# A change to a kernel

A Trainium2 kernel in raw Bass. Each change is traced through the code before it is run; then its result is given, and at the end why.

## The inputs

From the reference program:

~~~python
kernel_name = 'mk_seq_postln_d2_jaxref_r8_99eb1a'
~~~

The reference program's inputs, by name, type and shape:

~~~text
L0_attn_x: float32 [2, 1024, 128]
L0_attn_Wq: float32 [512, 128]
L0_attn_Wk: float32 [512, 128]
L0_attn_Wv: float32 [1024, 128]
L0_attn_Wg: float32 [1024, 128]
L0_attn_Wo: float32 [128, 1024]
L0_attn_gn_weight: float32 [1024]
L0_attn_gn_bias: float32 [1024]
L0_ffn_norm1_w: float32 [128]
L0_ffn_norm2_w: float32 [128]
L0_ffn_Wq: float32 [128, 128]
L0_ffn_Wdkv: float32 [64, 128]
L0_ffn_Wuk: float32 [128, 64]
L0_ffn_Wuv: float32 [128, 64]
L0_ffn_Wo: float32 [128, 128]
L0_ffn_ln_g: float32 [64]
L0_ffn_ln_b: float32 [64]
L0_ffn_gate_w: float32 [4, 128]
L0_ffn_gate_b: float32 [4]
L0_ffn_W1: float32 [4, 512, 128]
L0_ffn_b1: float32 [4, 512]
L0_ffn_W2: float32 [4, 128, 512]
L0_ffn_b2: float32 [4, 128]
L1_attn_Wq: float32 [128, 128]
L1_attn_bq: float32 [128]
L1_attn_Wk: float32 [128, 128]
L1_attn_bk: float32 [128]
L1_attn_Wv: float32 [128, 128]
L1_attn_bv: float32 [128]
L1_attn_Wo: float32 [128, 128]
L1_ffn_weight: float32 [128, 128]
~~~

## The kernel

This version passes the check below. Parts that the changes do not touch are left out, as marked.

~~~python
from contextlib import ExitStack
from itertools import accumulate
import concourse.bass as bass
from concourse import mybir
import numpy as np
F32 = mybir.dt.float32
BF16 = mybir.dt.bfloat16
I32 = mybir.dt.int32
U32 = mybir.dt.uint32
ALU = mybir.AluOpType
ACT = mybir.ActivationFunctionType
AX = mybir.AxisListType
P = 128
B, T = 2, 1024
NT = T // P
NTILE = B * NT
RH, RD, RV = 8, 64, 128
AH, AD = 16, 8
HG = 4
NG = AH // HG
NS = 3
# ... lines 22 to 25 left out
PARTS = 3
AROWS = 64
SROWS = PARTS * PARTS * AD
# ... lines 29 to 33 left out
QSCALE = AD ** -0.5
C = 512
QT = C // P
# ... lines 37 to 39 left out
W1S = 4
# ... lines 41 to 139 left out
        self.tensor, self.words, self.at, self.most = tensor, words, 0, 0
# ... lines 141 to 154 left out
def build(nc, d, out, phases=5):
    ctx = ExitStack()
    with ctx:
        words = 52000
        A = Arena(ctx.enter_context(nc.sbuf_tensor("arena", [P, words], F32)), words)
        PS = ctx.enter_context(nc.psum_tensor("banks", [P, 8, 512], F32))
        def sem(name):
            return ctx.enter_context(nc.semaphore(name))
# ... lines 163 to 166 left out
        q_dram = nc.dram_tensor("q_parts", [2, B, P, PARTS, T], BF16, kind="Internal").ap()
        q2_dram = nc.dram_tensor("q_two_parts", [2, B, P, 2, T], BF16, kind="Internal").ap()
        k_dram = nc.dram_tensor("k_parts", [2, B, 2, P, PARTS, T], BF16, kind="Internal").ap()
        xs_dram = [nc.dram_tensor(f"sorted_rows_{b}", [SORTED * P, P], F32, kind="Internal").ap() for b in range(B)]
        ys_dram = [nc.dram_tensor(f"expert_rows_{b}", [SORTED * P, P], F32, kind="Internal").ap() for b in range(B)]
# ... lines 172 to 178 left out
        newt = A.tile(2, 16)
        rstd = A.tile(16)
        epst = A.tile(2)
        sq = A.tile(P)
        xss, xrr = A.tile(NTILE), A.tile(NTILE)
# ... lines 184 to 204 left out
        on = A.tile(RH, P)
# ... lines 206 to 209 left out
        A.at = common_end
        slot = 3 * HG * T // 2
        slot_at = [common_end + k * slot for k in (0, 2, 1)]
        Qs, Ks, Qo, Ko = ([None] * NS for _ in range(4))
        for k in range(NS):
            A.at = slot_at[k]
            Qs[k], Ks[k] = A.tile(2, HG, C, dtype=BF16), A.tile(HG, T, dtype=BF16)
            Qo[k], Ko[k] = A.tile(2, HG // 2, C, dtype=BF16), A.tile(HG // 2, T, dtype=BF16)
            assert A.at == slot_at[k] + slot
        A.at = common_end + NS * slot
# ... lines 220 to 239 left out
        at = A.at
        A.at = turned_at
# ... lines 242 to 244 left out
        A.at = at
# ... lines 246 to 255 left out
        A.at = table_at
        w1 = [A.tile(HID) for _ in range(W1S)]
        A.at = latent_at
# ... lines 259 to 261 left out
        A.at = hn_at
# ... lines 263 to 265 left out
        A.at = yg_at
        yg = A.tile(NT, P)
        A.at = b2_at
        b2, w2 = A.tile(NE * P), A.tile(NE * EM, P)
        assert A.at <= b2_at + 4 * (PARTS * C // 2)
        A.at = pick_at
# ... lines 272 to 289 left out
        A.at = slot_at[1]
# ... lines 291 to 318 left out
        def chain(eng, s):
            def link(ins):
                counts[s.name] = counts.get(s.name, 0) + 1
                ins.then_inc(s, 1)
                eng.wait_ge(s, counts[s.name])
            return link
        def barrier(eng, n):
            eng.drain().then_inc(phase_end, 1)
            eng.wait_ge(phase_end, 5 * n)
        def rsqrt(eng, link, y, v, tmp, fused=True):
            link(eng.tensor_scalar(y.bitcast(I32), v.bitcast(I32), -0.5, RSQRT_SEED, ALU.mult, ALU.add))
            for k in range(3):
                if fused:
                    link(eng.scalar_tensor_tensor(out=tmp, in0=y, scalar=-0.5, in1=y, op0=ALU.mult, op1=ALU.mult))
                    link(eng.tensor_tensor(tmp, tmp, v, ALU.mult))
                    ins = eng.scalar_tensor_tensor(out=y, in0=tmp, scalar=1.5, in1=y, op0=ALU.add, op1=ALU.mult)
                    if k < 2:
                        link(ins)
                    continue
                link(eng.tensor_tensor(tmp, y, y, ALU.mult))
                link(eng.tensor_tensor(tmp, tmp, v, ALU.mult))
                link(eng.tensor_scalar(tmp, tmp, -0.5, 1.5, ALU.mult, ALU.add))
                ins = eng.tensor_tensor(y, y, tmp, ALU.mult)
# ... lines 342 to 347 stand in the diff
            return a.unsqueeze(2).to_broadcast([P, n, w])
        def statistics(v_, link, lo, hi):
            for i in range(lo, hi):
                ins = v_.bn_stats(stats[:, i, :], X[:, i, :])
            link(ins)
            for i in range(lo, hi):
                ins = v_.bn_aggr(mv[:, i, :], stats[:, i, :])
            link(ins)
        def layer_norm(dve, link, eps, lo=0, hi=NTILE):
            v_ = nc.vector
            link(v_.tensor_scalar(rstd[:, lo:hi], mv[:, lo:hi, 1], eps, None, ALU.add))
            link(rsqrt(v_, link, newt[:, 1, lo:hi], rstd[:, lo:hi], newt[:, 0, lo:hi]))
            for i in range(lo, hi):
                ins = v_.tensor_scalar(X[:, i, :], X[:, i, :], mv[:, i, 0:1], newt[:, 1, i:i + 1],
                                       ALU.subtract, ALU.mult)
            return ins
        def squares_of_x(act, link, b):
            act.wait_ge(x_ready, b + 1)
            for i in range(b * NT, (b + 1) * NT):
                ins = nc.scalar.activation(sq, X[:, i, :], ACT.Square, accum_out=xss[:, i:i + 1])
# ... lines 368 to 507 left out
        def _(dve):
# ... lines 509 to 511 left out
            for n in range(-1, NTILE + 2):
                this = 0 <= n < NTILE
                i = n - 1
                if 0 <= i < NTILE:
                    dve.wait_ge(o_squared, i + 1)
                    ready(dve, o_rstd, i)
                    v_.tensor_reduce(gvar, osq, AX.X, ALU.add).then_inc(var_summed, 1)
                if n + 1 < NTILE:
# ... lines 520 to 533 left out
                    v_.tensor_tensor(rot[(n + 1) % 2][:, 512:1024], rc[:, 512:1024], rs[:, 512:1024],
                                     ALU.add).then_inc(k_rotated, 1)
# ... lines 536 to 557 left out
                if this:
# ... lines 559 to 561 left out
                    elif n % NT < NT - 1:
                        dve.wait_ge(state_dec, n + 1)
                        v_.tensor_tensor(state[n % 2], stdec, bank(6), ALU.add).then_inc(state_ready, 1)
                    else:
                        v_.memset(epst[:, 0:1], 0.0).then_inc(state_ready, 1)
                i = n - 2
                if 0 <= i < NTILE:
                    dve.wait_ge(y_done, i + 1)
                    v_.tensor_tensor(X[:, i, :], bank(7)[:, 0:P], X[:, i, :], ALU.add).then_inc(y_added, 1)
# ... lines 571 to 582 left out
        def _(pool):
            g_ = nc.gpsimd
            link = chain(pool, pool_step)
            pool.wait_ge(load["qk"], 80)
            for n in range(-1, NTILE + 1):
                if 0 <= n < NTILE:
# ... lines 589 to 591 left out
                    if n % NT:
                        g_.tensor_tensor(stdec, state[(n - 1) % 2], gchunk, ALU.mult).then_inc(state_dec, 1)
                    else:
                        g_.memset(stdec[:, 0:1], 0.0).then_inc(state_dec, 1)
                i = n - 1
                if 0 <= i < NTILE:
# ... lines 598 to 600 left out
                    rsqrt(g_, link, grs, gvar, gnt[:, 0, :], fused=False).then_inc(o_rstd, 1)
# ... lines 602 to 613 left out
        def _(act):
# ... lines 615 to 621 left out
            for n in range(NTILE + 2):
# ... lines 623 to 635 left out
                if 0 <= i < NTILE:
                    act.wait_ge(onT_done, i + 1)
                    ready(act, u_ready, i)
                    for s in range(RH):
                        ins = s_.activation(ga[:, s, :], bank(4 + s // 4)[:, (s % 4) * P:(s % 4 + 1) * P],
                                            ACT.Identity, scale=gn[:, 0, s:s + 1], bias=gn[:, 1, s:s + 1])
# ... lines 642 to 655 left out
        load_w1s = [sem(f"load_w1_{z}") for z in range(W1S)]
        load4, load5 = sem("load_biased"), sem("load_ternary")
        u_squared, x2_ready = sem("u_squared"), sem("x2_ready")
        KINDS = ("normed", "turned", "turned_copied", "q_made", "lat_made", "lat_normed", "lat_turned",
                 "lat_copied", "k_made", "v_made", "v_kept", "q_rot_done", "q_full", "q_part0", "q_rem",
                 "q_part1", "q_part2", "k_rot_done", "k_full", "k_part0", "k_rem", "k_part1", "k_part2")
        pj = {k: sem("p_" + k) for k in KINDS}
        part_stored = [[sem(f"{w}_parts_stored_{c}") for c in range(2)] for w in "qk"]
# ... lines 664 to 669 stand in the diff
        score_done, exp_done, av_done = sem("score_done"), sem("exp_done"), sem("av_done")
        o_copied, mx_ready, m_split = sem("o_copied"), sem("mx_ready"), sem("m_split")
        e_picked, e_placed, e_steered, e_biased = (sem("e_" + k) for k in ("picked", "placed", "steered", "biased"))
        e_sorted = [sem(f"e_sorted_{b}") for b in range(B)]
        xs_loaded = [sem(f"sorted_loaded_{b}") for b in range(B)]
        ys_stored = [sem(f"expert_rows_stored_{b}") for b in range(B)]
        ys_back = [sem(f"expert_rows_back_{h}") for h in range(2)]
        x_summed, x_statted, x_rooted, x1_ready = (sem("x_" + k) for k in ("summed", "statted", "rooted", "scaled"))
        BLOCKS = 2 * B * NG
# ... lines 679 to 686 stand in the diff
        def tiles(m):
            return QT if m < BLOCKS and m % 2 == 0 else NT
        def first_unit(m):
            return sum(tiles(k) for k in range(m))
        us = [(m, j) for m in range(MS) for j in range(tiles(m))]
        NU = len(us)
        CROSS = first_unit(BLOCKS)
        def maxima_of(m, j):
            c = m % 2
            return (j, 0) if tiles(m) == QT else (QT * c + j // 2, j % 2)
        def queries(m, kt):
            c = m % 2
            return (c * C if m >= BLOCKS else max(kt * P, c * C)), (c + 1) * C
        def scanned(u):
            if u < CROSS:
# ... lines 702 to 726 stand in the diff
            for u in range(NU):
                scans.setdefault(scanned(u), []).append(u)
            for m in range(MS):
                end = first_unit(m + 1)
                after.setdefault(scanned(end - 1) + 1, []).append(("M", m))
                after.setdefault(end + 1 + O_LAG, []).append(("O", m))
                if m // 2 % NG == NG - 1:
                    bc = (m // 2 // NG, m % 2)
                    after.setdefault(end + 1 + N_LAG, []).append(("N", bc))
                    after.setdefault(end + 1 + Y_LAG, []).append(("Y", bc))
            for b in range(B):
                for step, e in experts_of(b):
                    after.setdefault(step, []).append(e)
            for step, e in ((-10, ("L", 0)), (-10, ("L", 1)), (-9, ("W", 0)), (-8, ("T", 0)), (-7, ("T", 1)),
# ... lines 741 to 746 stand in the diff
                    if 0 <= s < NU:
                        seq.append(("S", (s, h)))
                    if h % 2 == 0:
                        seq += [("A", (u, x)) for u in scans.get(s, [])[h // 2:h // 2 + 1] for x in range(HG // 2)]
                if 0 < s <= NU:
                    seq.append(("V", s - 1))
                seq += after.get(s, [])
            return seq + [("L", 3), ("T", 3), ("R", 2), ("P", 3), ("R", 3)]
        RINGED = "A M O N Y W T P H G C x h y D k q v".split()
        BY_ACT, BY_BOTH = "H x k".split(), "h"
        ring = [e for e in order() if e[0] in RINGED]
        place = {e: r for r, e in enumerate(ring)}
        by_dve = list(accumulate(int(e[0] not in BY_ACT) for e in ring))
        by_act = list(accumulate(int(e[0] in BY_ACT or e[0] in BY_BOTH) for e in ring))
        def emptied(eng, r):
            if ring[r][0] not in BY_ACT:
                eng.wait_ge(ring_dve, by_dve[r])
            if ring[r][0] in BY_ACT or ring[r][0] in BY_BOTH:
                eng.wait_ge(ring_act, by_act[r])
        def taken(eng, kind, k):
            emptied(eng, place[kind, k])
        def parted(eng, kind, m):
            eng.wait_ge(pj[kind], B * 2 + m + 1)
        def scored(m):
            return HG * first_unit(m + 1)
        def rows_of(b, i):
            return slice(i * P, (i + 1) * P)
        def attention():
# ... lines 775 to 777 left out
            def _(sp):
                def store_parts(l, b):
                    for c in range(2):
                        cols = slice(c * C, (c + 1) * C)
                        item = l * 4 + 2 * b + c
                        sp.wait_ge(pj["q_part2"], item + 1)
                        sp.dma_start(q_dram[l, b, :, :, cols], parts[0][c]).then_inc(part_stored[0][c], 16)
                        sp.dma_start(q2_dram[l, b, :, :, cols], parts[0][c][:, 0:2, :]) \
                          .then_inc(part_stored[0][c], 16)
                        sp.wait_ge(pj["k_part2"], item + 1)
                        sp.dma_start(k2_dram[l, b, :, :, cols], parts[1][c][:, 0:2, :]) \
                          .then_inc(part_stored[1][c], 16)
                        for m in range(1, PARTS):
                            sp.dma_start(k_dram[l, b, m - 1, :, 0:PARTS - m, cols], parts[1][c][:, m:PARTS, :]) \
                              .then_inc(part_stored[1][c], 16)
                            sp.dma_start(k_dram[l, b, m - 1, :, PARTS - m:PARTS, cols], parts[1][c][:, 0:m, :]) \
                              .then_inc(part_stored[1][c], 16)
                    for w in range(2):
                        for c in range(2):
                            sp.wait_ge(part_stored[w][c], 16 * PART_DMAS[w] * (l * B + b + 1))
                def load_stack(n, part):
                    l, b, g, k = n // (B * NG), n // NG % B, n % NG, n % NS
# ... lines 800 to 806 stand in the diff
                    q_two = q2_dram[l, b].rearrange(three, d=AD)
                    q_last = q_dram[l, b, :, PARTS - 1, :].rearrange(one, d=AD)
                    k_two = k2_dram[l, b].rearrange(three, d=AD)
                    k_last = k_dram[l, b, 0, :, 1, :].rearrange(one, d=AD)
# ... lines 811 to 825 stand in the diff
                            lo, hi = 24 * (m - 1), 24 * m
                            sp.dma_start(Ks[k][lo:hi], k_three[:, every, :]).then_inc(stack[k], 16)
                            sp.dma_start(Ko[k][AROWS + lo:AROWS + hi], k_three[:, odd, :]) \
                              .then_inc(stack[k], 16)
                        sp.dma_start(Ks[k][48:AROWS], k_two[:, every, :]).then_inc(stack[k], 16)
                        sp.dma_start(Ko[k][AROWS + 48:2 * AROWS], k_two[:, odd, :]).then_inc(stack[k], 16)
                        sp.dma_start(Ks[k][AROWS:SROWS], k_last[:, every, :]).then_inc(stack[k], 16)
                def load_picks_of(b):
                    sp.dma_start(b2, d["e_b2"].to_broadcast([P, NE * P])) \
                      .then_inc(load_picks, 16)
                    sp.dma_start(gateb, d["e_gateb"].to_broadcast([P, NE])).then_inc(load_picks, 16)
                    sp.dma_start(steps, d["c_steps"].to_broadcast([P, NT + SORTED + 1])).then_inc(load_picks, 16)
                    sp.dma_start(b1, d["e_b1"]).then_inc(load_picks, 16)
                    sp.dma_start(w2, d["e_w2"]).then_inc(load_picks, 16)
                def load_sorted(b):
                    sp.wait_ge(e_sorted[b], 16 * NT)
                    sp.dma_start(xs[b], xs_dram[b].rearrange("(i p) o -> p i o", p=P)).then_inc(xs_loaded[b], 16)
                def load_steer(b):
                    sp.wait_ge(e_steered, b + 1)
                    _, values = nc.values_load_multi_w_load_instructions(
                        whose_i[0:1, 0, :], (mybir.EngineType.SP,), min_val=0, max_val=(NE - 1) * HID,
                        skip_runtime_bounds_check_because="a count of at most 3 of 3 comparisons, times 512")
                    return values
                def load_w1(b, i, steer):
                    z = b * SORTED + i
                    if z >= W1S:
                        sp.wait_ge(ring_full, place["h", divmod(z - W1S, SORTED)] + 1)
                    sp.dma_start(w1[z % W1S], d["e_w1"][:, bass.ds(steer[i], HID)]).then_inc(load_w1s[z % W1S], 16)
                def store_rows(b, steer):
                    back = ys_dram[b].rearrange("(i p) o -> p i o", p=P)
                    for g in GROUPS:
                        for i in g:
                            if i + W1S < SORTED:
                                load_w1(b, i + W1S, steer)
# ... lines 860 to 872 stand in the diff
                load_picks_of(0)
# ... lines 874 to 915 stand in the diff
                        part = [nmp[k % 2][:, i, :] for i in range(PARTS)]
                        taken(pool, "M", k)
                        link(g_.tensor_copy(part[1], nm1))
                        g_.tensor_tensor(part[2], nm1, part[1], ALU.subtract).then_inc(m_split, 1)
                        pool.wait_ge(m_split, k + 1)
                        if n >= NS:
                            pool.wait_ge(score_done, scored(k - 2 * NS))
                        for i in range(PARTS):
                            row = Qs[n % NS][SROWS + i:SROWS + i + 1, c].rearrange("o h (j q) -> o (h j) q", q=P)
# ... lines 925 to 933 stand in the diff
                        pool.wait_ge(xs_cleared, 16 * B)
                        for t in range(NT):
                            g_.indirect_dma_start(xs_dram[k], bass.IndirectOffsetOnAxis(slot_i[:, t:t + 1], 0),
                                                  hn[:, t, :], None).then_inc(e_sorted[k], 16)
                    elif kind == "base":
                        t = slice(k * NT, (k + 1) * NT)
                        link(g_.tensor_tensor(U[:, t, :], X[:, t, :], U[:, t, :], ALU.add))
                    elif kind == "back":
                        pool.wait_ge(ys_stored[k], 16 * len(GROUPS))
                        for t in range(NT):
                            g_.indirect_dma_start(yg[:, t, :], None, ys_dram[k],
# ... lines 945 to 947 left out
                        g_.memset(pads[:, :, 0:1], 1.0)
                        g_.memset(pads[:, :, 1:VW - AD], 0.0).then_inc(padded, 1)
                    elif kind == "sum":
                        for c in range(2):
                            t = slice(k * NT + QT * c, k * NT + QT * (c + 1))
                            pool.wait_ge(ys_back[c], 16 * QT * (k + 1))
                            g_.tensor_tensor(X[:, t, :], U[:, t, :], yg[:, QT * c:QT * (c + 1), :], ALU.add) \
                              .then_inc(x_summed, 1)
                    elif kind == "root":
# ... lines 957 to 963 stand in the diff
                            parted(pool, "k_part1", k - 2)
                        g_.tensor_tensor(rem[1][k % 2], kq[1][k % 2], parts[1][k % 2][:, 0, :],
                                         ALU.subtract).then_inc(pj["k_rem"], 1)
                    elif kind == "k_part2":
                        parted(pool, "k_part1", k)
                        g_.tensor_tensor(parts[1][k % 2][:, 2, :], rem[1][k % 2], parts[1][k % 2][:, 1, :],
                                         ALU.subtract).then_inc(pj["k_part2"], 1)
                pool.wait_ge(load5, 16)
                g_.memset(ones, 1.0).then_inc(t_ones, 1)
            @block.tensor
            def _(pe):
# ... lines 975 to 977 left out
                steer = [None] * B
                why = "a count of at most 3 of 3 comparisons, times 512"
                for kind, k in order():
# ... lines 981 to 983 left out
                        if r >= len(RING):
                            emptied(pe, r - len(RING))
                    if kind == "A":
                        u, x = k
                        m, j = us[u]
# ... lines 989 to 996 stand in the diff
                        corner = not causal and (qt, kc) in ((0, 1), (NT - 1, 0))
                        first = ring_bank(r)
                        qc, qo = qt // QT, qt % QT * P
                        nc.tensor.matmul(bank(first)[:, 0:hi - lo], Qs[k_][0:AROWS, qc, 2 * x, qo:qo + P],
                                         Ks[k_][0:AROWS, 2 * x, lo:hi], start=True, stop=not (diag or corner))
                        ins = nc.tensor.matmul(bank(first + 1)[:, 0:hi - lo],
                                               Qo[k_][AROWS:2 * AROWS, qc, x, qo:qo + P],
                                               Ko[k_][AROWS:2 * AROWS, x, lo:hi],
                                               start=True, stop=not (diag or corner))
                        o = qt * P - lo if diag else (384 if qt == 0 else 0)
                        terms = ((0, 2), (1, 3)) if diag else (((4, 5),) if qt == 0 else ((6, 7),)) if corner else ()
                        for z, (one, two) in enumerate(terms):
                            for par in range(2):
                                rows = slice(AROWS * par, AROWS * (par + 1))
                                ins = nc.tensor.matmul(bank(first + par)[:, o:o + P], masks[rows, one, :],
                                                       masks[rows, two, :], start=False, stop=z == len(terms) - 1)
# ... lines 1013 to 1016 left out
                    elif kind == "S":
# ... lines 1018 to 1020 left out
                        if h == 0 and kt == 0:
                            if s == 0:
                                pe.wait_ge(ones_loaded, 16 * NS * 3)
                            pe.wait_ge(mrow[m % 2], PARTS * 16 * (m // 2 + 1))
                        q = HG * s + h
                        bq = bank(q % SCORES)
                        ready(pe, exp_done, q - SCORES + 1)
                        lo, hi = queries(m, kt)
                        o = lo - c * C
                        diag = m < BLOCKS and kt // QT == c
                        rows = MROWS if m < BLOCKS else MROWS + 2
                        ins = nc.tensor.matmul(bq[:, o:C], Ks[n % NS][0:rows, h, kt * P:(kt + 1) * P],
                                               Qs[n % NS][0:rows, c, h, o:C], start=True, stop=not diag)
                        if diag:
                            ins = nc.tensor.matmul(bq[:, o:o + P], identb, masks[:, 8, :], start=False, stop=True)
                        ins.then_inc(score_done, 1)
                    elif kind == "V":
                        m, kt = us[k]
                        n, c = divmod(m, 2)
                        b, g = divmod(n % (B * NG), NG)
                        pe.wait_ge(exp_done, HG * (k + 1))
# ... lines 1042 to 1046 left out
                        lo, hi = queries(m, kt)
# ... lines 1048 to 1104 left out
                    elif kind == "h":
# ... lines 1106 to 1112 left out
                        pe.wait_ge(load_w1s[u % W1S], 16 * (u // W1S + 1))
# ... lines 1114 to 1137 left out
                    elif kind == "v":
                        taken(pe, "D", k)
# ... lines 1140 to 1152 left out
                    elif kind == "P":
                        pe.wait_ge(t_quant, 1)
                        taken(pe, "T", k)
# ... lines 1156 to 1160 left out
            def _(act):
                link = chain(act, act_step)
                s_ = nc.scalar
                for kind, k in order():
                    if kind == "S":
                        s, h = k
                        m, kt = us[s]
                        q = HG * s + h
                        lo, hi = queries(m, kt)
                        o = lo - m % 2 * C
                        if h == 0:
                            ready(act, av_done, s - PROBS + 1)
                        act.wait_ge(score_done, q + 1)
                        s_.activation(Pr[s % PROBS][:, h, o:C], bank(q % SCORES)[:, o:C], ACT.Exp).then_inc(exp_done, 1)
                    elif kind == "W":
                        act.wait_ge(load5, 16)
                        s_.activation(twp, tw, ACT.Abs, accum_out=tsum).then_inc(t_abs, 1)
                    elif kind == "V":
                        m, kt = us[k]
                        if kt == tiles(m) - 1:
                            act.wait_ge(av_done, k + 1)
# ... lines 1182 to 1197 stand in the diff
                        act.wait_ge(load_gate, 32)
                        s_.activation(h2T[:, k[1] * C:(k[1] + 1) * C], bank(ring_bank(r)), ACT.Copy,
                                      scale=enorm[:, 1:2]).then_inc(ring_act, 1)
                    elif kind == "x":
                        b, g = k
                        r = place[kind, k]
                        act.wait_ge(ring_full, r + 1)
                        w = len(GROUPS[g]) * P
                        s_.activation(hsT[b][:, g * C:g * C + w], bank(ring_bank(r))[:, 0:w], ACT.Copy,
                                      scale=enorm[:, 1:2]).then_inc(ring_act, 1)
                    elif kind == "h":
# ... lines 1209 to 1212 left out
                        for z in range(EM // 2):
                            cols = slice(z * P, (z + 1) * P)
                            ins = s_.activation(hid[b][i % 2][:, cols], bank(ring_bank(r))[:, cols], ACT.Relu,
                                                bias=b1_of[:, i, z:z + 1])
                        ins.then_inc(ring_act, 1)
                    elif kind == "k":
                        r = place[kind, k]
                        act.wait_ge(ring_full, r + 1)
                        if k >= 2:
                            parted(act, "k_rem", k - 2)
                        s_.activation(kq[1][k % 2], bank(ring_bank(r)), ACT.Identity, bias=bqk[:, 1:2]) \
                          .then_inc(ring_act, 1)
                    elif kind in ("k_part0", "q_part0"):
                        w = "qk".index(kind[0])
                        taken(act, kind[0], k)
                        stored_wait(act, 1, w, k)
                        s_.activation(parts[w][k % 2][:, 0, :], kq[w][k % 2], ACT.Copy).then_inc(pj[kind], 1)
                    elif kind in ("k_part1", "q_part1"):
# ... lines 1231 to 1234 left out
            def _(dve):
                v_ = nc.vector
                link = chain(dve, dve_step)
                steer = [None] * B
                for kind, k in order():
# ... lines 1240 to 1243 left out
                    if kind == "A":
# ... lines 1245 to 1251 left out
                        if x == HG // 2 - 1 and j == tiles(m) - 1:
                            taken(dve, "A", k)
                            one, two = (mx[m % 2][:, kc, :] for kc in range(2))
                            if tiles(m) == QT:
                                two = one
                            v_.tensor_tensor(one, one, two, ALU.max).then_inc(mx_ready, 1)
                    elif kind == "M":
                        ready(dve, mrow[k % 2], PARTS * 16 * (k // 2))
                        row = bk[0:MAXIMA, 0:P]
                        part = [nmp[k % 2][:, i, :] for i in range(PARTS)]
# ... lines 1262 to 1265 left out
                    elif kind == "O":
# ... lines 1267 to 1274 left out
                        taken(dve, "O", k)
                    elif kind == "N":
                        b, c = k
                        v_.tensor_copy(OT[:, c * C:(c + 1) * C], bk).then_inc(ring_dve, 1)
                    elif kind == "Y":
                        b, c = k
                        t = slice(b % B * NT + QT * c, b % B * NT + QT * (c + 1))
                        y = bk.rearrange("p (t e) -> p t e", t=QT)
                        v_.tensor_tensor((U if b < B else X)[:, t, :], y, X[:, t, :], ALU.add).then_inc(ring_dve, 1)
                    elif kind == "G":
                        dve.wait_ge(load_picks, 80 * (k + 1))
                        v_.tensor_tensor(logit, bk[:, 0:NT * NE].rearrange("p (i e) -> p i e", e=NE),
                                         gateb.unsqueeze(1).to_broadcast([P, NT, NE]), ALU.add).then_inc(ring_dve, 1)
                        taken(dve, "G", k)
# ... lines 1289 to 1292 left out
                        link(v_.tensor_scalar(left, hot[:, :, 0], -1.0, 1.0, ALU.mult, ALU.add))
# ... lines 1294 to 1298 left out
                    elif kind == "C":
                        ranks = bk[:, 0:(NT + 1) * NE].rearrange("p (t e) -> p t e", e=NE)
                        sizes, cnt = steps[:, 0:NT], ranks[:, NT, :]
                        link(v_.tensor_tensor(over, spread(cnt, NE, NT),
                                              sizes.unsqueeze(1).to_broadcast([P, NE, NT]), ALU.is_gt))
                        link(v_.tensor_reduce(need, over, AX.X, ALU.add))
                        for e in range(1, NE):
                            link(v_.tensor_tensor(start[:, e:e + 1], start[:, e - 1:e], need[:, e - 1:e], ALU.add))
                        v_.scalar_tensor_tensor(out=rank, in0=start.unsqueeze(1).to_broadcast([P, NT, NE]),
                                                scalar=float(P), in1=ranks[:, 0:NT, :],
                                                op0=ALU.mult, op1=ALU.add).then_inc(ring_dve, 1)
                        taken(dve, "C", k)
                        link(v_.tensor_tensor(rank, rank, hot, ALU.mult))
                        link(v_.tensor_reduce(slot_f, rank, AX.X, ALU.add))
                        v_.tensor_copy(slot_i, slot_f).then_inc(e_placed, 1)
                    elif kind == "steer":
                        number = steps[:, NT:NT + SORTED + 1]
                        link(v_.tensor_tensor(past, spread(number, SORTED + 1, NE - 1),
                                              start[:, 1:NE].unsqueeze(1).to_broadcast([P, SORTED + 1, NE - 1]),
                                              ALU.is_ge))
# ... lines 1319 to 1324 stand in the diff
                                in1=b1[:, e * EM:(e + 1) * EM].unsqueeze(1).to_broadcast([P, SORTED + 1, EM]),
                                op0=ALU.is_equal, op1=ALU.mult))
                            if e:
                                ins = v_.tensor_tensor(b1_of, b1_of, pick1, ALU.add)
                                if e < NE - 1:
                                    link(ins)
                        ins.then_inc(e_biased, 1)
                    elif kind == "h":
                        b, i = k
                        dve.wait_ge(e_biased, b + 1)
                        for z in range(EM // 2, EM):
                            cols = slice(z * P, (z + 1) * P)
                            ins = v_.tensor_scalar(hid[b][i % 2][:, cols], bank(ring_bank(r) + 1)[:, cols], b1_of[:, i, z:z + 1], 0.0,
                                                   ALU.add, ALU.max)
                        ins.then_inc(ring_dve, 1)
                    elif kind == "y":
                        b, i = k
                        if i == 0:
                            dve.wait_ge(e_steered, b + 1)
                            _, steer[b] = nc.values_load_multi_w_load_instructions(
                                whose_i[0:1, 1, :], (mybir.EngineType.DVE,), min_val=0, max_val=(NE - 1) * P,
                                skip_runtime_bounds_check_because="a count of at most 3 of 3 comparisons, times 128")
                        v_.tensor_tensor(xs[b][:, i, :], bk[:, 0:P], b2[:, bass.ds(steer[b][i], P)],
                                         ALU.add).then_inc(ring_dve, 1)
                    elif kind == "stat":
# ... lines 1350 to 1357 left out
                    elif kind == "scale":
                        dve.wait_ge(x_rooted, k + 1)
                        for i in range(k * NT, (k + 1) * NT):
                            ins = v_.tensor_scalar(X[:, i, :], X[:, i, :], mv[:, i, 0:1], newt[:, 1, i:i + 1],
                                                   ALU.subtract, ALU.mult)
                        ins.then_inc(x1_ready, 1)
                    elif kind == "D":
                        v_.tensor_copy(hT1[k % 2], bk).then_inc(ring_dve, 1)
                    elif kind == "q":
                        if k >= 2:
                            parted(dve, "q_part0", k - 2)
                        v_.tensor_scalar(kq[0][k % 2], bk, bqk[:, 0:1], QSCALE, ALU.add, ALU.mult).then_inc(ring_dve, 1)
                    elif kind == "q_rem":
# ... lines 1371 to 1373 left out
                        v_.tensor_tensor(rem[0][k % 2], kq[0][k % 2], parts[0][k % 2][:, 0, :],
                                         ALU.subtract).then_inc(pj["q_rem"], 1)
                    elif kind == "q_part2":
                        parted(dve, "q_part1", k)
                        v_.tensor_tensor(parts[0][k % 2][:, 2, :], rem[0][k % 2], parts[0][k % 2][:, 1, :],
                                         ALU.subtract).then_inc(pj["q_part2"], 1)
                    elif kind == "v":
                        b, c = divmod(k, 2)
                        v_.tensor_tensor(V[:, b, 4 * c:4 * c + 4, :, 0:AD],
                                         bk.rearrange("p (t h e) -> p t h e", t=4, e=AD),
                                         bv.rearrange("p (h e) -> p h e", e=AD).unsqueeze(1)
                                         .to_broadcast([P, 4, AH, AD]), ALU.add).then_inc(ring_dve, 1)
# ... lines 1386 to 1400 left out
                    elif kind == "R":
                        taken(dve, "P", k)
                        lo, hi = k * QT, (k + 1) * QT
                        statistics(v_, link, lo, hi)
                        link(v_.tensor_scalar(rstd[:, lo:hi], mv[:, lo:hi, 1], 1e-5, None, ALU.add))
                        rsqrt(v_, link, newt[:, 1, lo:hi], rstd[:, lo:hi], newt[:, 0, lo:hi]).then_inc(t_rstd, 1)
# ... lines 1407 to 1431 left out
        def projector(eng):
            def wait(kind, m):
                if m >= 0:
                    eng.wait_ge(pj[kind], m + 1)
# ... lines 1436 to 1438 left out
        def stored_wait(eng, layer, w, m):
            if layer * 4 + m >= 2:
                eng.wait_ge(part_stored[w][m % 2], 16 * PART_DMAS[w] * (layer * B + m // 2))
        def first_part(eng, wait, made, layer, w, m):
            x = "qk"[w]
            wait(x + "_full", m)
            stored_wait(eng, layer, w, m)
# ... lines 1446 to 1473 left out
        def latent_projections():
# ... lines 1475 to 1478 left out
            def _(pool):
                g_ = nc.gpsimd
                wait, made = projector(pool)
                pad_values(pool)
                for kind, m in schedule():
# ... lines 1484 to 1489 left out
                    elif kind == "k_rem":
                        first_rest(g_, wait, made, 1, m)
                    elif kind == "k_part2":
                        third_part(g_, wait, made, 1, m)
# ... lines 1494 to 1537 left out
            def _(act):
# ... lines 1539 to 1542 left out
                for kind, m in schedule():
# ... lines 1544 to 1550 left out
                    elif kind == "lat_copied":
                        wait("lat_turned", m)
                        wait("v_made", m - 2)
                        made(s_.activation(latT[c], bank(7)[0:KV, :], ACT.Identity, scale=lnp[:, 0:1],
                                           bias=lnp[:, 1:2]), kind)
# ... lines 1556 to 1565 left out
            def _(dve):
# ... lines 1567 to 1570 left out
                for kind, m in schedule():
                    b, c = divmod(m, 2)
                    if kind == "x_normed":
                        layer_norm(dve, link, 1e-5, NT, NTILE).then_inc(x_ready, 1)
                        dve.wait_ge(x_ready, B)
# ... lines 1576 to 1601 left out
                    elif kind in ("q_rot_done", "k_rot_done"):
                        w = "qk".index(kind[0])
                        x = "qk"[w]
                        scale = 1.0 if w else QSCALE
                        wait(x + "_made", m)
                        wait(x + "_full", m - 1)
                        cols = slice(c * C, (c + 1) * C)
# ... lines 1609 to 1650 left out
~~~

## The check

Each version is built for the chip and then run in the instruction-level simulator with its race detector on. The run must end, and the outputs must be finite and agree with the reference within bounds. A version can fail by a data race, a semaphore race, a deadlock, NaN or inf, wrong values, a read of memory that it has not written, or a refusal by the build. The simulator fills memory that was never written with NaN and refuses most reads of bytes that still belong to an earlier tile. The race detector takes semaphore waits and drains, with what follows from them, as order. Queue order serves between TensorE's matmuls and transposes, except in the row-tile case below; on another engine it does not order a compute instruction's write after an earlier compute instruction's read, whatever the distance. It also counts as data races, when nothing orders them, two engines on one PSUM bank and 32-partition quadrant, reads included; two matmuls from different row tiles of one tiling mode into one bank and quadrant; and two Pool instructions in which different Q7 cores both read or both write the same 16 partitions, the cores being counted from each operand's start partition. A wait on an engine's compute instruction covers its earlier compute instructions. Most reads of SBUF or PSUM bytes last written under another tensor's name are refused, padding included.

## Change 1, to the kernel above

~~~diff
--- before.py
+++ after.py
@@ -342,6 +342,12 @@
                 if k < 2:
                     link(ins)
             return ins
+        def root_of(eng, link, y, v, tmp):
+            link(eng.tensor_tensor(y, v, epst[:, 1:2].to_broadcast(list(v.shape)), ALU.pow))
+            link(eng.tensor_tensor(tmp, y, y, ALU.mult))
+            link(eng.tensor_tensor(tmp, tmp, v, ALU.mult))
+            link(eng.tensor_scalar(tmp, tmp, -0.5, 1.5, ALU.mult, ALU.add))
+            return eng.tensor_tensor(y, y, tmp, ALU.mult)
         def heads(a, n=RH):
             return a.rearrange("p (h v) -> p h v", h=n)
         def spread(a, n, w):
@@ -664,6 +670,7 @@
         PART_DMAS = (2, 5)
         padded = sem("padded")
         stack = [sem(f"stack_loaded_{k}") for k in range(NS)]
+        stack_late = [sem(f"late_queries_loaded_{k}") for k in range(NS)]
         mrow = [sem(f"max_rows_loaded_{k}") for k in range(2)]
         ones_loaded = sem("ones_loaded")
         ring_full, ring_dve, ring_act = sem("ring_full"), sem("ring_used_by_dve"), sem("ring_used_by_act")
@@ -679,8 +686,8 @@
         MS = 2 * BLOCKS
         RING = (4, 6)
         SCORES, AV_BANK = 3, 3
-        STACK_DMAS = 21
-        LOAD_AT = ((4, 7), (0, 8))
+        STACK_DMAS, LATE_DMAS = 14, 7
+        LOAD_AT = {7: (0, 3), 10: (1, 4), 11: (9, 12)}
         LEADS = (11, 12)
         BACK_AT = (18, 17)
         GROUPS = [range(4 * g, min(4 * g + 4, SORTED)) for g in range((SORTED + 3) // 4)]
@@ -702,25 +709,24 @@
                 return u - LEADS[0]
             if u < CROSS + NT:
                 return CROSS - 7 + (u - CROSS) // 2
-            return u - LEADS[1]
+            return max(u - LEADS[1], CROSS - 7 + NT // 2)
         def experts_of(b):
             z = first_unit(2 * NG * (b + 1)) + 1 + Y_LAG
             one, two = 2 * b, 2 * b + 1
-            at = [(1, ("norm", b)), (4, ("H", (b, 0))), (4, ("H", (b, 1))), (5, ("G", b)),
-                  (7, ("C", b)), (7, ("sort", b)), (8, ("steer", b)), (8, ("base", b)),
+            at = [(-7, ("square", (b, 0))), (-6, ("square", (b, 1))), (0, ("square", (b, 2))), (1, ("square", (b, 3))),
+                  (1, ("norm", b)), (4, ("H", (b, 0))), (4, ("H", (b, 1))), (5, ("G", b)),
+                  (7, ("C", b)), (7, ("sort", b)), (8, ("steer", b)), (9, ("bias", b)), (9, ("base", b)),
                   (14, ("x", (b, 0))), (14, ("x", (b, 1))), (15, ("x", (b, 2)))]
             for i in range(SORTED + 1):
                 step = 15 + min(i, SORTED - 1) // 4
                 at += [(step, ("h", (b, i)))] * (i < SORTED) + [(step, ("y", (b, i - 1)))] * (i > 0)
-            at += [(BACK_AT[b], ("back", b)), (22, ("sum", b)), (24, ("stat", (b, 0))), (24, ("stat", (b, 1))),
-                   (25, ("root", b)), (26, ("scale", b)), (26, ("D", one)), (26, ("D", two)),
-                   (27, ("k", one)), (27, ("q", one)), (27, ("k_part0", one)), (27, ("q_part0", one)),
-                   (27, ("k_rem", one)), (27, ("q_rem", one)),
-                   (28, ("k", two)), (28, ("q", two)), (28, ("k_part0", two)), (28, ("k_part1", one)),
-                   (28, ("k_rem", two)), (28, ("q_part0", two)), (28, ("q_part1", one)), (28, ("k_part2", one)),
-                   (28, ("q_rem", two)), (28, ("q_part2", one)),
-                   (29, ("k_part1", two)), (29, ("q_part1", two)), (29, ("k_part2", two)), (29, ("q_part2", two)),
-                   (29, ("v", one)), (30, ("v", two))]
+            at += [(BACK_AT[b], ("back", b)), (22, ("sum", b)), (23, ("stat", (b, 0))), (24, ("stat", (b, 1))),
+                   (24, ("root", b)), (25, ("scale", b)), (26, ("D", one)), (26, ("D", two)),
+                   (26, ("k", one)), (26, ("q", one)), (26, ("k_part0", one)), (26, ("k_rem", one)), (26, ("q_part0", one)),
+                   (27, ("k", two)), (27, ("q", two)), (27, ("q_rem", one)), (27, ("k_part1", one)), (27, ("k_part2", one)),
+                   (27, ("q_part1", one)), (27, ("q_part2", one)), (27, ("k_part0", two)), (27, ("k_rem", two)),
+                   (28, ("q_part0", two)), (28, ("q_rem", two)), (28, ("k_part1", two)), (28, ("k_part2", two)),
+                   (28, ("q_part1", two)), (28, ("q_part2", two)), (29, ("v", one)), (30, ("v", two))]
             return [(z + d, e) for d, e in at]
         def order():
             after, scans = {}, {}
@@ -741,6 +747,7 @@
                             (-6, ("P", 0)), (-5, ("P", 1)), (-4, ("R", 0)), (-3, ("R", 1)),
                             (0, ("L", 2)), (3, ("T", 2)), (5, ("P", 2))):
                 after.setdefault(NU + step, []).append(e)
+            assert max(map(len, scans.values())) <= HG // 2
             seq = []
             for s in range(min(scans), NU + Y_LAG + 2):
                 for h in range(HG):
@@ -800,7 +807,8 @@
                     if part == 0 and n >= NS:
                         sp.wait_ge(score_done, scored(2 * (n - NS) + 1))
                     if n > 1:
-                        sp.wait_ge(score_done, HG * (first_unit(2 * (n - 2)) + LOAD_AT[l][part]))
+                        at = LOAD_AT.get(n, (0, 8) if l else (4, 7))
+                        sp.wait_ge(score_done, HG * max(first_unit(2 * (n - 2)) + at[part], 1))
                     three = "(h d) i t -> (d i) h t"
                     one = "(h d) t -> d h t"
                     q_three = q_dram[l, b].rearrange(three, d=AD)
@@ -811,15 +819,14 @@
                     every, odd = slice(g * HG, (g + 1) * HG), slice(g * HG + 1, (g + 1) * HG, 2)
                     for c in range(2 * part):
                         cols = slice(c * C, (c + 1) * C)
+                        loaded = (stack, stack_late)[c][k]
                         for m in range(1, PARTS):
                             lo, hi = 24 * (m - 1), 24 * m
-                            sp.dma_start(Qs[k][lo:hi, c], q_three[:, every, cols]).then_inc(stack[k], 16)
-                            sp.dma_start(Qo[k][AROWS + lo:AROWS + hi, c], q_three[:, odd, cols]) \
-                              .then_inc(stack[k], 16)
-                        sp.dma_start(Qs[k][48:AROWS, c], q_two[:, every, cols]).then_inc(stack[k], 16)
-                        sp.dma_start(Qo[k][AROWS + 48:2 * AROWS, c], q_two[:, odd, cols]) \
-                          .then_inc(stack[k], 16)
-                        sp.dma_start(Qs[k][AROWS:SROWS, c], q_last[:, every, cols]).then_inc(stack[k], 16)
+                            sp.dma_start(Qs[k][lo:hi, c], q_three[:, every, cols]).then_inc(loaded, 16)
+                            sp.dma_start(Qo[k][AROWS + lo:AROWS + hi, c], q_three[:, odd, cols]).then_inc(loaded, 16)
+                        sp.dma_start(Qs[k][48:AROWS, c], q_two[:, every, cols]).then_inc(loaded, 16)
+                        sp.dma_start(Qo[k][AROWS + 48:2 * AROWS, c], q_two[:, odd, cols]).then_inc(loaded, 16)
+                        sp.dma_start(Qs[k][AROWS:SROWS, c], q_last[:, every, cols]).then_inc(loaded, 16)
                     if part == 0:
                         for m in range(1, PARTS):
                             k_three = k_dram[l, b, m - 1].rearrange(three, d=AD)
@@ -860,13 +867,21 @@
                         t = slice(g[0], g[-1] + 1)
                         taken(sp, "y", (b, g[-1]))
                         sp.dma_start(back[:, t, :], xs[b][:, t, :]).then_inc(ys_stored[b], 16)
+                def load_all(n):
+                    load_stack(n, 0)
+                    load_stack(n, 1)
+                def route(b, paced):
+                    steer = load_steer(b)
+                    for i in range(W1S):
+                        sp.wait_ge(score_done, HG * (paced + i))
+                        load_w1(b, i, steer)
+                    load_sorted(b)
+                    store_rows(b, steer)
                 store_parts(0, 0)
                 for n in range(NG):
-                    load_stack(n, 0)
-                    load_stack(n, 1)
+                    load_all(n)
                 store_parts(0, 1)
-                load_stack(4, 0)
-                load_stack(4, 1)
+                load_all(4)
                 sp.wait_ge(pj["v_kept"], 4)
                 for t, src in ((gate, d["e_gate"]), (enorm, d["k_norm"])):
                     sp.dma_start(t, src).then_inc(load_gate, 16)
@@ -874,42 +889,29 @@
                 for t, name in ((wqkv, "a_wqkv"), (bqk, "a_bqk")):
                     sp.dma_start(t, d[name]).then_inc(load4, 16)
                 sp.dma_start(bv, d["a_bv"].to_broadcast([P, P])).then_inc(load4, 16)
-                for n in (5, 6):
-                    load_stack(n, 0)
-                    load_stack(n, 1)
-                load_stack(7, 0)
-                steer = load_steer(0)
-                for i in range(W1S):
-                    load_w1(0, i, steer)
-                load_sorted(0)
-                load_stack(7, 1)
-                store_rows(0, steer)
+                load_all(5)
+                load_all(6)
+                load_all(7)
+                route(0, first_unit(10) + 3)
                 store_parts(1, 0)
-                load_stack(8, 0)
-                load_stack(8, 1)
+                load_all(8)
+                load_all(9)
                 load_picks_of(1)
-                for n in (9, 10):
-                    load_stack(n, 0)
-                    load_stack(n, 1)
+                load_all(10)
                 taken(sp, "Y", (1, 1))
                 sp.dma_start(wout, d["a_wo"]).then_inc(load4, 16)
-                load_stack(11, 0)
-                steer = load_steer(1)
-                for i in range(W1S):
-                    load_w1(1, i, steer)
-                load_sorted(1)
-                load_stack(11, 1)
-                store_rows(1, steer)
+                route(1, first_unit(17) + 8)
+                load_all(11)
                 store_parts(1, 1)
                 for n in range(3 * NG, 4 * NG):
-                    load_stack(n, 0)
-                    load_stack(n, 1)
+                    load_all(n)
                 sp.wait_ge(score_done, scored(MS - 3))
                 sp.dma_start(tw, d["t_w"]).then_inc(load5, 16)
             @block.gpsimd
             def _(pool):
                 g_ = nc.gpsimd
                 link = chain(pool, pool_step)
+                link(g_.memset(epst[:, 1:2], -0.5))
                 for kind, k in order():
                     if kind == "M":
                         n, c = divmod(k, 2)
@@ -925,9 +927,9 @@
                             g_.dma_start(row, nmp[k % 2][:, i, :]).then_inc(mrow[k % 2], 16)
                     elif kind == "norm":
                         t = slice(k * NT, (k + 1) * NT)
-                        pool.wait_ge(u_squared, k + 1)
+                        pool.wait_ge(u_squared, 4 * (k + 1))
                         link(g_.tensor_scalar(xss[:, t], xss[:, t], 1.0 / P, 1e-6, ALU.mult, ALU.add))
-                        link(rsqrt(g_, link, xrr[:, t], xss[:, t], newt[:, 0, t], fused=False))
+                        link(root_of(g_, link, xrr[:, t], xss[:, t], newt[:, 0, t]))
                         g_.tensor_tensor(hn, U[:, t, :], spread(xrr[:, t], NT, P), ALU.mult).then_inc(e_normed, 1)
                     elif kind == "sort":
                         pool.wait_ge(e_placed, k + 1)
@@ -957,7 +959,7 @@
                         t = slice(k * NT, (k + 1) * NT)
                         pool.wait_ge(x_statted, 2 * (k + 1))
                         link(g_.tensor_scalar(rstd[:, t], mv[:, t, 1], 1e-5, None, ALU.add))
-                        rsqrt(g_, link, newt[:, 1, t], rstd[:, t], newt[:, 0, t], fused=False).then_inc(x_rooted, 1)
+                        root_of(g_, link, newt[:, 1, t], rstd[:, t], newt[:, 0, t]).then_inc(x_rooted, 1)
                     elif kind == "k_rem":
                         parted(pool, "k_part0", k)
                         if k >= 2:
@@ -989,8 +991,11 @@
                         n, c = divmod(m, 2)
                         k_ = n % NS
                         causal = m < BLOCKS
-                        if x == 0 and j == 0 and c == 0:
-                            pe.wait_ge(stack[k_], 16 * STACK_DMAS * (n // NS + 1))
+                        if x == 0 and j == 0:
+                            if c:
+                                pe.wait_ge(stack_late[k_], 16 * LATE_DMAS * (n // NS + 1))
+                            else:
+                                pe.wait_ge(stack[k_], 16 * STACK_DMAS * (n // NS + 1))
                         qt, kc = maxima_of(m, j)
                         lo, hi = kc * C, (min((kc + 1) * C, (qt + 1) * P) if causal else (kc + 1) * C)
                         diag = causal and kc == c
@@ -1182,16 +1187,15 @@
                             if m >= 2:
                                 act.wait_ge(ring_full, place["O", m - 2] + 1)
                             s_.activation(osb[:, m % 2, :], bank(AV_BANK), ACT.Copy).then_inc(o_copied, 1)
-                    elif kind == "Y" and k[0] < B and k[1] == 1:
-                        b = k[0]
-                        taken(act, "Y", k)
-                        for i in range(b * NT, (b + 1) * NT):
+                    elif kind == "square":
+                        b, q = k
+                        taken(act, "Y", (b, q // 2))
+                        for i in range(b * NT + 2 * q, b * NT + 2 * q + 2):
                             ins = s_.activation(sq, U[:, i, :], ACT.Square, accum_out=xss[:, i:i + 1])
-                            if i % NT < NT - 1:
+                            if i % 2 == 0:
                                 link(ins)
-                            else:
-                                ins.then_inc(u_squared, 1)
-                                act.wait_ge(u_squared, b + 1)
+                        ins.then_inc(u_squared, 1)
+                        act.wait_ge(u_squared, 4 * b + q + 1)
                     elif kind == "H":
                         r = place[kind, k]
                         act.wait_ge(ring_full, r + 1)
@@ -1319,6 +1323,7 @@
                         link(v_.tensor_reduce(whose, past, AX.X, ALU.add))
                         v_.tensor_scalar(whose_i[:, 0, :], whose, float(HID), None, ALU.mult)
                         v_.tensor_scalar(whose_i[:, 1, :], whose, float(P), None, ALU.mult).then_inc(e_steered, 1)
+                    elif kind == "bias":
                         for e in range(NE):
                             link(v_.scalar_tensor_tensor(
                                 out=pick1 if e else b1_of, in0=spread(whose, SORTED + 1, EM), scalar=float(e),
~~~

### Trace

1. The hunks, in order.
- `root_of`: new helper, `ALU.pow` with `epst[:, 1:2]` broadcast, then one Newton step.
- `stack_late[k]`: three new semaphores.
- `STACK_DMAS, LATE_DMAS = 14, 7`; `LOAD_AT` becomes a dict on n = 7, 10, 11.
- `scanned`: clamp at `CROSS - 7 + NT // 2`.
- `experts_of`: new events `square` and `bias`; later events move.
- `order`: an assert on scans per step.
- `load_stack`: new pacing wait; c = 1 query DMAs increment `stack_late`.
- SP program: `route(b, paced)`, new order of loads.
- Pool: memset of `epst[:, 1:2]`, `u_squared` wait times 4, `root_of` in `norm` and `root`.
- PE `A`: separate wait for c = 1.
- ACT: squares in four pieces.
- DVE: `steer` split from `bias`.

2. DMA counts. Part 0 issues 2×2+3 = 7 key DMAs on `stack`. Part 1 issues 7 for c = 0 on `stack` and 7 for c = 1 on `stack_late`. 14 and 7 match the constants. PE waits at the first `A` of each m, and `A` for m = 2n reads only `qc` = 0 (`maxima_of` gives qt = j < 4, or `QT*c + j//2`). For odd m qt lies in 4..7, behind the `stack_late` wait. Do loads of n and n+3 share a semaphore in flight? Load n+3 waits `scored(2*n+1)`, which follows both PE waits of n, so they do not.

3. Unit numbers. BLOCKS = 16, MS = 32, `first_unit(2n)` = 12n up to CROSS = 96, then 8 per m; NU = 224. Old scans: u = 95 at 84; u = 96..103 at 89..92; u = 104 at 92 as a third entry. The slice `[h//2:h//2+1]` takes only two, which would drop u = 104 in the passing code. The count again: u = 104 is not below `CROSS + NT` = 104, so 104−12 = 92, joining u = 102 and 103. That conflicts with a passing kernel unless the old `order` differed in left-out lines or LEADS; the printed `LEADS = (11, 12)` gives this, so only the new values are relied on. New: u = 104 and 105 both at 93, u = 106 at 94. The maximum is 2, and the assert holds.

4. Event steps. b = 0: z = 48+1+Y_LAG. Y(0,0) sits at 40+1+Y_LAG = z−8, Y(0,1) at z. Squares at z−7 and z−6 wait Y(b,0); squares at z and z+1 wait Y(b,1), appended after Y in the same step. q = 0,1 read tiles 0..3 and q = 2,3 tiles 4..7, matching `q // 2`. Each square ends with `act.wait_ge(u_squared, 4*b+q+1)`, ordering writes of `sq`. Pool waits 4, then 8. `link` counts: `order()` is walked once per engine, so the counts stay consistent.

5. Can the earlier squares of b = 1 overwrite `xss` under a reader? They write columns 8..15; `norm` 0 touches 0..7. No overlap.

6. `steer` and `bias`. `bias` reads `whose`, written behind `link`. `base` on Pool moves from 8 to 9 with no Pool event between. `bias` for b = 1 rewrites `b1_of`; ACT's reads for b = 0 were drained through later ring slots (`taken(dve, "C", k)` follows PE's `emptied`). `b1` is covered by `load_picks` at `G`.

7. SP pacing against deadlock. `route(0, 63)` waits scores up to 4×66. First, `load_all(7)` part 0 waits `scored(9)` = 4×60 and part 1 4×63. Scores to unit 66 need stack 5 only, plus scans at step 66 of u = 77 (n = 6), all loaded. n = 7 scans begin at u = 84, step 73. PE's `x` at z+14 = 63+Y_LAG needs `load_sorted(0)`, issued after score step 65 completes. That requires 63+Y_LAG ≥ 65; Y_LAG is in left-out lines, and `O_LAG`, `N_LAG` precede it, so it is likely at least a few steps. `store_parts(1,0)` needs events to z+28 = 77+Y_LAG, before the scan of u = 96 at step 89: Y_LAG up to 11 fits, and these events moved no later than before (29 to 28).

8. b = 1. z = 97+Y_LAG. `load_all(9)` now precedes `load_picks_of(1)`: its waits are `scored(13)` = 4×96... recomputed: `first_unit(14)` = 84, part 1 at 84+8 = 92. `G` at z+5 is later than 92, so the picks arrive. Does `load_picks_of(1)` overwrite `b2`, `w2` under readers of b = 0? It follows `store_parts(1,0)`, which waits all part events. `load_all(10)`: `scored(15)` = 96, then 97 and 100, all before `G` at 102+Y_LAG. `route(1, 104+8)` waits steps 112..115; `x` sits at 111+Y_LAG, so Y_LAG ≥ 3 suffices for 114 ≤ step; the first `h` sits at 112+Y_LAG. `load_all(11)` now comes after `store_rows(1)`, needing `y` events to z+17 = 114+Y_LAG (SORTED near 11). n = 11 begins at u = 96+48 = 144, scanned at 132. It waits `scored(17)` = 112, then 121 and 124. `store_parts(1,1)` needs step 125+Y_LAG, and n = 12 is scanned at 160−12 = 148. No cycle for moderate Y_LAG.

9. Aliased buffers under moved events. `D`, `k`, `q` at 26–28 write `kq`, `parts`, with `b2`, `w2` sized to four part buffers at `b2_at`. The writers follow `scale`, `root`, `stat`, `sum`, `back`, `ys_stored`, hence all `y` events. Order on ACT: `k`one, `k_part0`, `q_part0`, `k`two, `k_part1`one (needs Pool `k_rem`one, earlier), `q_part1`one (needs DVE `q_rem`one, which needs `q_part0`one, earlier). Counters per kind still rise in k order. `D` two is not held behind `k` one beyond ring slots, and every wait points backwards in `order()`.

10. Stack 7 part 1 now loads before `route(0)`, stack 11 after it. Does any slot alias expert buffers? `A.at = slot_at[1]` at line 290 allocates something in slot 1 (n = 7, 10); its contents are left out. Part 0 of stack 7 already preceded the route, which limits the exposure.

11. `epst[:, 1:2]`. Written by a linked Pool memset over 128 partitions before any `root_of`. Other printed use is `epst[:, 0:1]` in an earlier phase. Each Q7 core reads its own partitions. `pow(v, −0.5)` with v ≥ 1e-6 is finite, and the Newton step keeps it. All operands are fp32 in SBUF. Whether `tensor_tensor` with `ALU.pow` on GpSimd is accepted: the Trainium skill does not say. The free-dimension broadcast form matches `spread` operands already given to `g_.tensor_tensor`.

12. Weighing. No printed line yields a certain fault. The riskiest new access is PE's read of `Qs[k_][..., 1, ...]`, closed by `pe.wait_ge(stack_late[k_], 16 * LATE_DMAS * (n // NS + 1))`. The open risks are the build's treatment of `pow` on Pool, the unseen Y_LAG in the paced waits, and aliasing in slot 1. The forecast is a pass.

Verdict before the run: it passes the check (chance of passing: 62 in 100).

### Result

The version passed the check. It also gave the right result on a Trainium2 chip.

## Why change 1 passed

A near version failed with a data race:

~~~text
RaceCondition: Single-core race (core 0)
READ(arena) without proper synchronization with prior op WRITE(arena) that updates late_queries_loaded_2 to 240, but this READ only waited on late_queries_loaded_2 >= 224. The prior op is SDMA packets on HWDGE queue of SP (qSPDynamicHW) engines 0,1,2,3,4,5,6,7,8,9,10,11 (#284 on engine 0).
Prior Instruction I-3831 :  SP DMACopy out=[dt.bfloat16@arena_set+24996:[[104000, 24], [512, 4], [1, 512]]] in=[dt.bfloat16@q_parts_set+786944:[[1024, 24], [24576, 4], [1, 512]]] queue=qSPDynamicHW mode=Copy oob_is_err=True cce_op=AluOpType.bypass single_packet=False ant_dge_precooked=True  update:S[late_queries_loaded_2]+=16
[cut]
~~~

From that version to this one:

~~~diff
--- before.py
+++ after.py
@@ -710,5 +710,5 @@
             if u < CROSS + NT:
                 return CROSS - 7 + (u - CROSS) // 2
-            return u - LEADS[1]
+            return max(u - LEADS[1], CROSS - 7 + NT // 2)
         def experts_of(b):
             z = first_unit(2 * NG * (b + 1)) + 1 + Y_LAG
@@ -748,4 +748,5 @@
                             (0, ("L", 2)), (3, ("T", 2)), (5, ("P", 2))):
                 after.setdefault(NU + step, []).append(e)
+            assert max(map(len, scans.values())) <= HG // 2
             seq = []
             for s in range(min(scans), NU + Y_LAG + 2):
~~~

The weak spot is the new wait `pe.wait_ge(stack_late[k_], ...)`. It is emitted only inside the `A` event with `x == 0 and j == 0`, so that event must exist for every odd m. The deciding rule is in the code: `scans.get(s, [])[h // 2:h // 2 + 1]` emits at most two units per step.

Without the clamp, u = 102, 103 and 104 all scan at step 92, and u = 104 is dropped. That unit is m = 17, j = 0 (n = 8, c = 1, slot 2), so its wait for 16×7×3 = 336 vanishes. PE keeps only the 224 from n = 5, which is the message's `>= 224`. The value 240 is the first late DMA of n = 8, `Qs[k][lo:hi, c]` over 24 partitions. The reader is not named; it is likely the `A` matmul of u = 105.

`max(u - LEADS[1], CROSS - 7 + NT // 2)` puts u = 104 and 105 at step 93, and the assert bounds each step at 2.

The earlier kernel dropped the same unit, but its single wait at c = 0 covered all 21 DMAs. It likely survived the missing maxima because they only shift the exponent (lines left out). The near version on a chip: not run.

The trace in hindsight. Steps 2 and 3 decided it together: the wait stands at each first `A`, and no step holds more than two scans. The trace never joined them, so it missed that u = 104 carries the `stack_late` wait.

Step 3 is false in "conflicts with a passing kernel unless the old `order` differed in left-out lines": the slice and LEADS are printed, and the old code does drop u = 104 at step 92.

Steps 7 and 8 rested on the unprinted Y_LAG and SORTED, as did step 6's "no Pool event between" (an `M` event could fall there). Step 10 rested on left-out aliasing. Step 9 misnames the writers: `D` writes `hT1`, `k` and `q` (at 26 and 27) write `kq`, and the part events write `parts`. Step 8's first figure, `scored(13)` = 4×96, is false; its recount to 84 is right. The result, with the chip run, settles `pow` on Pool, the paced waits and slot 1.

To carry over. When a change attaches a new semaphore wait to one event of a generated schedule, run the schedule builder by hand and confirm that each event carrying the wait is emitted, especially where a slice caps the entries per step.
